# A change to a kernel

A Trainium2 kernel in raw Bass. Each change is traced through the code before it is run; then its result is given, and at the end why.

## The inputs

The reference program's inputs, by name, type and shape:

~~~text
x: float32 [8192, 64]
adj: float32 [8192, 8192]
L0_gnn_u: float32 [8192, 64]
L1_gnn_W: float32 [128, 64]
L1_gnn_b: float32 [64]
L2_gnn_W: float32 [64, 64]
L3_gnn_W: float32 [64, 128]
~~~

## The kernel

This version passes the check below.

~~~python
from contextlib import ExitStack
import concourse.bass as bass
from concourse import mybir
N = 8192
F = 64
P = 128
TILES = N // P
BLOCK_TILES = 8
BLOCKS = TILES // BLOCK_TILES
COLS = BLOCK_TILES * P
BANK = 512
BANKS = COLS // BANK
FEATS = BLOCK_TILES * F
CHUNK_TILES = 2
CHUNKS = 30
RING = 6
LOADS = CHUNKS // RING
CACHED = TILES - CHUNKS * CHUNK_TILES - 1
MIDDLE = CHUNKS // 2
SOURCE_BLOCKS = (2, 3, 1, 4, 5, 6, 0, 7)
SOURCES = [B * BLOCK_TILES + t for B in SOURCE_BLOCKS for t in range(BLOCK_TILES)]
APART = slice(2 * BLOCK_TILES - 1 - CACHED, 2 * BLOCK_TILES)
SINGLE, *KEPT = SOURCES[APART]
del SOURCES[APART]
BLOCK_AT = {next(i for i, J in enumerate(SOURCES) if J // BLOCK_TILES == B) // CHUNK_TILES: rank
            for rank, B in enumerate(SOURCE_BLOCKS)}
FIRST_ORDER = list(range(CHUNKS))
LATER_ORDER = [(n + RING) % CHUNKS for n in range(CHUNKS)]
BOTH_SUMMED = 14
SUMMED_TILES = ([(0, 1) if c < BOTH_SUMMED else (0,) for c in range(CHUNKS)],
                [() if c < BOTH_SUMMED else (1,) for c in range(CHUNKS)])
LAYERS = 4
P_DROP = 0.1
LN_EPS = 1e-5
L2_EPS = 1e-12
LEAST_DEGREE = 2.0 ** -100
HAS_SELF = (False, True, True, False)
HAS_TOP = (False, True, False, True)
SUMS_DEGREE = (True, True, False, False)
FIRST_STEPS, PROLOGUE_STEPS, EPILOGUE_STEPS = 2, 8, (8, 19, 8, 3)
EPILOGUE_ROOTS = (1, 2, 1, 0)
PROLOGUE_AT = {0: (0, 1), 3: (2,), 6: (3,), 10: (4,), 14: (5,), 18: (6,), 22: (7,)}
def place_of(layer, n):
    return n if layer % 2 == 0 else n * -1 + (BLOCKS - 1)
def tops_before(layer):
    return BLOCKS * sum(HAS_TOP[:layer])
def chunk_uses(layer, n, use):
    return layer * (BLOCKS * LOADS - 1) + 1 + n * LOADS + use
def gnn_stack(nc, x_in, stream_in, single_in, cached_in, u_in, w1_in, b1_in, w2_in, w3_in, x_out):
    fp32 = mybir.dt.float32
    ALU = mybir.AluOpType
    ACT = mybir.ActivationFunctionType
    X = mybir.AxisListType.X
    ctx = ExitStack()
    with ctx:
        def sbuf(name, shape):
            return ctx.enter_context(nc.sbuf_tensor(name, shape, fp32))
        def psum(name, shape):
            return ctx.enter_context(nc.psum_tensor(name, shape, fp32))
        def sem(name):
            return ctx.enter_context(nc.semaphore(name))
        x = sbuf("x", [P, TILES * F])
        h = [sbuf(f"h{i}", [P, TILES * F]) for i in range(2)]
        u = h[1]
        ring = [sbuf(f"ring{i}", [P, CHUNK_TILES * COLS]) for i in range(RING)]
        single = sbuf("single", [P, COLS])
        cache = sbuf("cache", [P, BLOCKS * CACHED * COLS])
        y_sb = sbuf("y_sb", [P, COLS])
        own_h = sbuf("own_h", [P, FEATS])
        own_hT = sbuf("own_hT", [P, COLS])
        row_sum = sbuf("row_sum", [P, COLS])
        ident = sbuf("ident", [P, P])
        ones = sbuf("ones", [P, 1])
        below = sbuf("below", [P, LAYERS, F])
        above = sbuf("above", [P, LAYERS, F])
        squares, z_sb = row_sum[:, 0:FEATS], row_sum[:, FEATS:2 * FEATS]
        early_squares, early_z = y_sb[:, 0:FEATS], y_sb[:, FEATS:2 * FEATS]
        mean = sbuf("mean", [P, BLOCK_TILES])
        to_root = sbuf("to_root", [P, 2 * BLOCK_TILES])
        rooted = sbuf("rooted", [P, 2 * BLOCK_TILES])
        inverse = sbuf("inverse", [P, 2 * BLOCK_TILES])
        inv_deg = sbuf("inv_deg", [P, BLOCK_TILES])
        degree = sbuf("degree", [P, TILES])
        deg_rsqrt = sbuf("deg_rsqrt", [P, TILES])
        Y = psum("Y", [P, COLS])
        HT = psum("HT", [P, COLS])
        Z = psum("Z", [P, FEATS])
        TOP = psum("TOP", [P, FEATS])
        DEG = psum("DEG", [P, BANK])
        x_loaded = [sem(f"x_loaded{i}") for i in range(4)]
        weights_loaded = sem("weights_loaded")
        weights_clear = sem("weights_clear")
        consts_ready = sem("consts_ready")
        chunk_loaded = [sem(f"chunk_loaded{i}") for i in range(RING)]
        single_loaded = sem("single_loaded")
        cache_loaded = sem("cache_loaded")
        chunk_multiplied = sem("chunk_multiplied")
        chunk_summed = sem("chunk_summed")
        half_summed = sem("half_summed")
        single_multiplied = sem("single_multiplied")
        rest_summed = sem("rest_summed")
        h_blocks = sem("h_blocks")
        own_h_ready = sem("own_h_ready")
        hT_done = sem("hT_done")
        hT_copied = sem("hT_copied")
        first_bank_done = sem("first_bank_done")
        y_copied = sem("y_copied")
        z_done = sem("z_done")
        root_asked = sem("root_asked")
        root_done = sem("root_done")
        dve_step = sem("dve_step")
        gp_step = sem("gp_step")
        out_stored = sem("out_stored")
        block = ctx.enter_context(nc.Block())
        def own(buf, b):
            return buf[:, bass.ds(b * FEATS, FEATS)]
        def by_tile(ap):
            return ap.rearrange("p (t f) -> p t f", f=F)
        def spread(ap):
            return ap.unsqueeze(2).to_broadcast([P, BLOCK_TILES, F])
        @block.sync
        def _(sp):
            def load_block(layer, n, b, first):
                blocks = layer * BLOCKS + n
                order = FIRST_ORDER if first else LATER_ORDER
                if first and 0 < layer <= 2:
                    sp.wait_ge(chunk_summed, layer * BLOCKS * CHUNKS + RING)
                    sp.wait_ge(rest_summed, 2 * layer * BLOCKS + 1)
                for i, c in enumerate(order):
                    if i == MIDDLE and not (first and layer > 0):
                        sp.wait_ge(single_multiplied, blocks + 1)
                        if layer == 0:
                            sp.wait_ge(rest_summed, 2 * n + 1)
                        sp.dma_start(single[:, :], single_in[b]).then_inc(single_loaded, 16)
                        if layer == 0:
                            sp.dma_start(cache[:, bass.ds(b * CACHED * COLS, CACHED * COLS)],
                                         cached_in[b]).then_inc(cache_loaded, 16)
                    if first and layer > 0 and i < RING:
                        continue
                    sp.wait_ge(chunk_multiplied, blocks * CHUNKS + i + 1)
                    if SUMS_DEGREE[layer] and (i < RING or SUMMED_TILES[layer][order[i - RING]]):
                        sp.wait_ge(chunk_summed, blocks * CHUNKS + i + 1)
                    sp.dma_start(ring[c % RING][:, :], stream_in[b, LATER_ORDER.index(c)]).then_inc(chunk_loaded[c % RING], 16)
            for layer in range(LAYERS):
                load_block(layer, 0, place_of(layer, 0), True)
                with sp.Fori(1, BLOCKS) as n:
                    load_block(layer, n, sp.snap(place_of(layer, n)), False)
        @block.gpsimd
        def _(gp):
            nc.gpsimd.memset(above[:, :, :], 0.0).then_inc(weights_clear, 1)
            nc.gpsimd.memset(ident[:, :], 0.0)
            nc.gpsimd.memset(ones[:, :], 1.0)
            nc.gpsimd.memset(below[:, 0, :], 0.0).then_inc(gp_step, 1)
            gp.wait_ge(gp_step, 1)
            nc.gpsimd.affine_select(out=ident[:, :], in_=ident[:, :], compare_op=ALU.not_equal, fill=1.0,
                                    base=0, pattern=[[-1, P]], channel_multiplier=1)
            nc.gpsimd.affine_select(out=below[:, 0, :], in_=below[:, 0, :], compare_op=ALU.not_equal,
                                    fill=1.0, base=0, pattern=[[-1, F]],
                                    channel_multiplier=1).then_inc(gp_step, 1)
            gp.wait_ge(gp_step, 2)
            nc.gpsimd.affine_select(out=below[:, 0, :], in_=below[:, 0, :], compare_op=ALU.not_equal,
                                    fill=1.0, base=-F, pattern=[[-1, F]],
                                    channel_multiplier=1).then_inc(consts_ready, 1)
            for layer in range(1, LAYERS):
                gp.wait_ge(h_blocks, (layer + 1) * BLOCKS)
                with gp.Fori(0, BLOCKS) as n:
                    b = gp.snap(place_of(layer, n))
                    gp.wait_ge(chunk_multiplied, (layer * BLOCKS + n) * CHUNKS + RING)
                    nc.gpsimd.tensor_copy(own_h[:, :], own(h[layer % 2], b)).then_inc(own_h_ready, 1)
                    if layer == LAYERS - 1:
                        gp.wait_ge(h_blocks, (layer + 1) * BLOCKS + n + 1)
                        gp.dma_start(x_out[:, bass.ds(b * FEATS, FEATS)], own(x, b)).then_inc(out_stored, 16)
            gp.wait_ge(out_stored, 16 * BLOCKS)
        @block.scalar
        def _(act):
            quarter = TILES * F // 4
            for q in (1, 0, 2, 3):
                part = slice(q * quarter, (q + 1) * quarter)
                act.dma_start(x[:, part], x_in[:, part]).then_inc(x_loaded[q], 16)
                act.dma_start(u[:, part], u_in[:, part]).then_inc(x_loaded[q], 16)
            act.wait_ge(weights_clear, 1)
            act.dma_start(above[0:F, 1, :], w1_in[0:F, :]).then_inc(weights_loaded, 16)
            act.dma_start(above[F:F + 1, 1, :], b1_in).then_inc(weights_loaded, 16)
            act.dma_start(above[0:F, 3, :], w3_in[0:F, :]).then_inc(weights_loaded, 16)
            for half in (slice(0, F), slice(F, 2 * F)):
                act.dma_start(below[half, 1, :], w1_in[F:2 * F, :]).then_inc(weights_loaded, 16)
                act.dma_start(below[half, 2, :], w2_in).then_inc(weights_loaded, 16)
                act.dma_start(below[half, 3, :], w3_in[F:2 * F, :]).then_inc(weights_loaded, 16)
            def root(number):
                act.wait_ge(root_asked, number)
                nc.scalar.activation(rooted[:, :], to_root[:, :], ACT.Sqrt).then_inc(root_done, 1)
            with act.Fori(0, BLOCKS) as n:
                root(n + 1)
            roots = BLOCKS
            for layer in range(LAYERS):
                with act.Fori(0, BLOCKS) as b:
                    if HAS_TOP[layer]:
                        act.wait_ge(hT_done, tops_before(layer) + b + 1)
                        for k in range(BANKS):
                            cols = slice(k * BANK, (k + 1) * BANK)
                            nc.scalar.copy(own_hT[0:F, cols], HT[0:F, cols]).then_inc(hT_copied, 1)
                    for k in range(BANKS):
                        if k < BANKS - 1:
                            act.wait_ge(first_bank_done, layer * BLOCKS + b + 1)
                        else:
                            act.wait_ge(chunk_multiplied, (layer * BLOCKS + b + 1) * CHUNKS + RING)
                        cols = slice(k * BANK, (k + 1) * BANK)
                        nc.scalar.copy(y_sb[:, cols], Y[:, cols]).then_inc(y_copied, 1)
                    for r in range(EPILOGUE_ROOTS[layer]):
                        root(roots + b * EPILOGUE_ROOTS[layer] + r + 1)
                roots += BLOCKS * EPILOGUE_ROOTS[layer]
        @block.tensor
        def _(pe):
            def multiply(h_now, tiles, first, last, place):
                done = []
                for k in range(BANKS):
                    for J, cols, half in tiles:
                        mm = nc.tensor.matmul(
                            Y[half * F:(half + 1) * F, k * BANK:(k + 1) * BANK],
                            h_now[:, J * F:(J + 1) * F], place(cols, k), start=first, stop=last)
                    done.append(mm)
                return done
            def fixed(buf, k):
                return buf[:, k * BANK:(k + 1) * BANK]
            def own_part(layer, n):
                pe.wait_ge(own_h_ready, (layer - 1) * BLOCKS + n + 1)
                for t in range(BLOCK_TILES):
                    cols = slice(t * P, (t + 1) * P)
                    if HAS_SELF[layer]:
                        nc.tensor.matmul(Y[0:F, cols], own_h[:, t * F:(t + 1) * F], ident[:, :],
                                         start=False, stop=False)
                if HAS_TOP[layer]:
                    for t in range(BLOCK_TILES):
                        cols = slice(t * P, (t + 1) * P)
                        mm = nc.tensor.matmul(HT[0:F, cols], own_h[:, t * F:(t + 1) * F], ident[:, :],
                                              start=True, stop=True)
                    mm.then_inc(hT_done, 1)
            def finish(layer, n):
                blocks = layer * BLOCKS + n
                pe.wait_ge(h_blocks, blocks + BLOCKS)
                if SUMS_DEGREE[layer]:
                    pe.wait_ge(chunk_summed, (blocks + 1) * CHUNKS + RING)
                    for t in range(BLOCK_TILES):
                        nc.tensor.matmul(DEG[:, t:t + 1], row_sum[:, t * P:(t + 1) * P], ones[:, :],
                                         start=True, stop=True)
                if HAS_TOP[layer]:
                    pe.wait_ge(hT_copied, (tops_before(layer) + n + 1) * BANKS)
                    for t in range(BLOCK_TILES):
                        nc.tensor.matmul(TOP[:, t * F:(t + 1) * F], own_hT[:, t * P:(t + 1) * P],
                                         above[:, layer, :], start=True, stop=True)
                pe.wait_ge(y_copied, (blocks + 1) * BANKS)
                for t in range(BLOCK_TILES):
                    mm = nc.tensor.matmul(Z[:, t * F:(t + 1) * F], y_sb[:, t * P:(t + 1) * P],
                                          below[:, layer, :], start=True, stop=True)
                mm.then_inc(z_done, 1)
            def one_block(layer, n, b, first):
                h_now = h[layer % 2]
                blocks = layer * BLOCKS + n
                if not (first and layer == 0):
                    pe.wait_ge(y_copied, blocks * BANKS)
                if first and layer > 0:
                    pe.wait_ge(h_blocks, (layer + 1) * BLOCKS - 1)
                for i, c in enumerate(FIRST_ORDER if first else LATER_ORDER):
                    rank = BLOCK_AT.get(c)
                    if first and layer == 0 and rank is not None:
                        pe.wait_ge(h_blocks, rank + 1)
                    elif first and rank == BLOCKS - 2:
                        pe.wait_ge(h_blocks, (layer + 1) * BLOCKS)
                    if i == 1 and not first:
                        finish(layer, n - 1)
                    elif i == 1 and layer > 0:
                        finish(layer - 1, BLOCKS - 1)
                    if i == MIDDLE:
                        pe.wait_ge(single_loaded, (layer * (BLOCKS - 1) + n + 1) * 16)
                        multiply(h_now, [(SINGLE, single, 1)], False, False,
                                 fixed)[-1].then_inc(single_multiplied, 1)
                        if layer == 0:
                            pe.wait_ge(cache_loaded, (n + 1) * 16)
                        for m, J in enumerate(KEPT):
                            def kept(_, k):
                                return cache[:, bass.ds((b * CACHED + m) * COLS + k * BANK, BANK)]
                            multiply(h_now, [(J, cache, 0)], False, False, kept)
                        if HAS_SELF[layer] or HAS_TOP[layer]:
                            own_part(layer, n)
                    pe.wait_ge(chunk_loaded[c % RING], chunk_uses(layer, n, i // RING) * 16)
                    buf = ring[c % RING]
                    tiles = [(SOURCES[c * CHUNK_TILES + k], buf[:, k * COLS:(k + 1) * COLS], k)
                             for k in range(CHUNK_TILES)]
                    done = multiply(h_now, tiles, i == 0, i == CHUNKS - 1, fixed)
                    done[-1].then_inc(chunk_multiplied, 1)
                done[0].then_inc(first_bank_done, 1)
            pe.wait_ge(consts_ready, 2)
            for layer in range(LAYERS):
                if layer == 1:
                    pe.wait_ge(weights_loaded, 9 * 16)
                one_block(layer, 0, place_of(layer, 0), True)
                with pe.Fori(1, BLOCKS) as n:
                    one_block(layer, n, pe.snap(place_of(layer, n)), False)
            finish(LAYERS - 1, BLOCKS - 1)
        @block.vector
        def _(dve):
            nc.vector.memset(mean[:, 0:1], 0.0).then_inc(chunk_multiplied, RING)
            nc.vector.memset(mean[:, 1:2], 0.0).then_inc(chunk_summed, RING)
            nc.vector.memset(mean[:, 2:3], 0.0).then_inc(single_multiplied, 1)
            nc.vector.memset(mean[:, 3:4], 0.0).then_inc(rest_summed, 1)
            nc.vector.memset(to_root[:, :], 1.0).then_inc(dve_step, 1)
            nc.vector.memset(own_hT[:, :], 0.0).then_inc(dve_step, 1)
            dve.wait_ge(dve_step, FIRST_STEPS)
            nc.vector.memset(own_hT[F:F + 1, :], 1.0).then_inc(consts_ready, 1)
            class Chain:
                def __init__(self, before):
                    self.before, self.steps = before, 0
                def __call__(self, instruction):
                    self.steps += 1
                    instruction.then_inc(dve_step, 1)
                    dve.wait_ge(dve_step, self.before + self.steps)
            def ask_roots(chain, roots):
                dve.wait_ge(root_done, roots)
            def add(chain, out, a, c):
                chain(nc.vector.tensor_tensor(out, a, c, ALU.add))
            def copy(chain, out, a):
                chain(nc.vector.tensor_scalar(out, a, 1.0, None, ALU.mult))
            def new_state(chain, xs, z):
                add(chain, z_sb, z, xs)
                copy(chain, xs, z_sb)
            def layer_norm(chain, hs, roots, scale=None, last=None, scratch=(z_sb, squares)):
                z, sq = scratch
                c3, s3 = by_tile(z), by_tile(sq)
                first = slice(0, BLOCK_TILES)
                chain(nc.vector.tensor_reduce(mean[:, :], c3, X, ALU.add))
                chain(nc.vector.scalar_tensor_tensor(out=c3, in0=spread(mean[:, :]), scalar=-1.0 / F, in1=c3,
                                                     op0=ALU.mult, op1=ALU.add))
                chain(nc.vector.tensor_tensor(sq, z, z, ALU.mult))
                chain(nc.vector.tensor_reduce(inverse[:, first], s3, X, ALU.add))
                nc.vector.tensor_scalar(to_root[:, first], inverse[:, first], 1.0 / F, LN_EPS, ALU.mult,
                                        ALU.add).then_inc(root_asked, 1)
                dve.wait_ge(root_done, roots)
                chain(nc.vector.reciprocal(inverse[:, first], rooted[:, first]))
                if scale is not None:
                    chain(scale(inverse[:, first]))
                done = nc.vector.scalar_tensor_tensor(out=by_tile(hs), in0=c3, scalar=0.0,
                                                      in1=spread(inverse[:, first]), op0=ALU.max, op1=ALU.mult)
                if last is None:
                    done.then_inc(h_blocks, 1)
                else:
                    chain(done)
                    last().then_inc(h_blocks, 1)
            def block_ended(count):
                dve.wait_ge(h_blocks, count)
            def prologue(n, chain):
                b = SOURCE_BLOCKS[n]
                dve.wait_ge(x_loaded[b // 2], 32)
                chain(nc.vector.tensor_copy(early_z, own(x, b)))
                layer_norm(chain, own(h[0], b), n + 1, scratch=(early_z, early_squares),
                           scale=lambda r: nc.vector.tensor_scalar(r, r, 1.0 / (1.0 - P_DROP), None, ALU.mult),
                           last=lambda: nc.vector.scalar_tensor_tensor(
                               out=own(h[0], b), in0=own(u, b), scalar=P_DROP, in1=own(h[0], b),
                               op0=ALU.is_ge, op1=ALU.mult))
                block_ended(n + 1)
            def sum_chunk(layer, n, i, c, before, after, halves, behind_rest):
                start = (layer * BLOCKS + n) * CHUNKS + RING
                dve.wait_ge(chunk_loaded[c % RING], chunk_uses(layer, n, i // RING) * 16)
                tiles = [ring[c % RING][:, k * COLS:(k + 1) * COLS] for k in SUMMED_TILES[layer][c]]
                if before == 0:
                    step = (nc.vector.tensor_tensor(row_sum[:, :], tiles[0], tiles[1], ALU.add)
                            if len(tiles) == 2 else nc.vector.tensor_copy(row_sum[:, :], tiles[0]))
                else:
                    if behind_rest:
                        dve.wait_ge(rest_summed, 2 * (layer * BLOCKS + n) + 3)
                    else:
                        dve.wait_ge(chunk_summed, start + before)
                    step = nc.vector.tensor_tensor(row_sum[:, :], row_sum[:, :], tiles[0], ALU.add)
                    if len(tiles) == 2:
                        step.then_inc(half_summed, 1)
                        dve.wait_ge(half_summed, n * (BOTH_SUMMED - 1) + halves + 1)
                        step = nc.vector.tensor_tensor(row_sum[:, :], row_sum[:, :], tiles[1], ALU.add)
                step.then_inc(chunk_summed, after - before)
            def sum_rest(layer, n, b, before):
                blocks = layer * BLOCKS + n
                dve.wait_ge(chunk_summed, blocks * CHUNKS + RING + before)
                if layer == 0:
                    dve.wait_ge(single_loaded, (n + 1) * 16)
                    dve.wait_ge(cache_loaded, (n + 1) * 16)
                kept = [cache[:, bass.ds((b * CACHED + m) * COLS, COLS)] for m in range(CACHED)]
                for m, tile in enumerate([single[:, :], kept[0]] if layer == 0 else kept[1:]):
                    if m:
                        dve.wait_ge(rest_summed, 2 * blocks + m + 1)
                    nc.vector.tensor_tensor(row_sum[:, :], row_sum[:, :], tile, ALU.add).then_inc(rest_summed, 1)
            def sum_tiles(layer, n, b, first):
                order = FIRST_ORDER if first else LATER_ORDER
                last = max(i for i, c in enumerate(order) if SUMMED_TILES[layer][c])
                before = halves = 0
                behind_rest = False
                for i, c in enumerate(order):
                    if i == MIDDLE:
                        sum_rest(layer, n, b, before)
                        behind_rest = True
                    if layer == 0 and first and i in PROLOGUE_AT:
                        for k in PROLOGUE_AT[i]:
                            prologue(k, Chain(FIRST_STEPS + k * PROLOGUE_STEPS))
                    if SUMMED_TILES[layer][c]:
                        after = CHUNKS if i == last else i + 1
                        sum_chunk(layer, n, i, c, before, after, halves, behind_rest)
                        behind_rest = False
                        halves += before > 0 and len(SUMMED_TILES[layer][c]) == 2
                        before = after
                dve.wait_ge(chunk_summed, (layer * BLOCKS + n + 1) * CHUNKS + RING)
            def epilogue(layer, n, b, chain, roots):
                blocks = layer * BLOCKS + n
                xs, hs = own(x, b), own(h[(layer + 1) % 2], b)
                z, z3, Z3, s3 = z_sb, by_tile(z_sb), by_tile(Z[:, :]), by_tile(squares)
                deg, rsq = (a[:, bass.ds(b * BLOCK_TILES, BLOCK_TILES)] for a in (degree, deg_rsqrt))
                lo, hi = slice(0, BLOCK_TILES), slice(BLOCK_TILES, 2 * BLOCK_TILES)
                dve.wait_ge(z_done, blocks + 1)
                if layer == 0:
                    copy(chain, deg, DEG[:, lo])
                    new_state(chain, xs, Z[:, :])
                    layer_norm(chain, hs, roots + 1)
                elif layer == 1:
                    chain(nc.vector.scalar_tensor_tensor(out=deg, in0=DEG[:, lo], scalar=1.0, in1=deg,
                                                         op0=ALU.add, op1=ALU.add))
                    chain(nc.vector.tensor_scalar(inv_deg[:, :], deg, 1.0, None, ALU.max))
                    chain(nc.vector.reciprocal(inv_deg[:, :], inv_deg[:, :]))
                    chain(nc.vector.tensor_tensor(z3, Z3, spread(inv_deg[:, :]), ALU.mult))
                    add(chain, z, TOP[:, :], z)
                    chain(nc.vector.scalar_tensor_tensor(out=squares, in0=z, scalar=0.0, in1=z,
                                                         op0=ALU.max, op1=ALU.mult))
                    chain(nc.vector.tensor_reduce(mean[:, :], s3, X, ALU.add))
                    chain(nc.vector.tensor_scalar(to_root[:, lo], mean[:, :], L2_EPS ** 2, None, ALU.max))
                    nc.vector.tensor_scalar(to_root[:, hi], deg, LEAST_DEGREE, None,
                                            ALU.max).then_inc(root_asked, 1)
                    dve.wait_ge(root_done, roots + 1)
                    chain(nc.vector.reciprocal(inverse[:, :], rooted[:, :]))
                    chain(nc.vector.scalar_tensor_tensor(out=rsq, in0=deg, scalar=0.0, in1=inverse[:, hi],
                                                         op0=ALU.is_gt, op1=ALU.mult))
                    chain(nc.vector.scalar_tensor_tensor(out=z3, in0=z3, scalar=0.0,
                                                         in1=spread(inverse[:, lo]), op0=ALU.max, op1=ALU.mult))
                    new_state(chain, xs, z)
                    layer_norm(chain, hs, roots + 2,
                               scale=lambda r: nc.vector.tensor_tensor(r, r, rsq, ALU.mult))
                elif layer == 2:
                    chain(nc.vector.tensor_tensor(z3, Z3, spread(rsq), ALU.mult))
                    new_state(chain, xs, z)
                    layer_norm(chain, hs, roots + 1)
                else:
                    chain(nc.vector.reciprocal(inv_deg[:, :], deg))
                    chain(nc.vector.tensor_tensor(z3, Z3, spread(inv_deg[:, :]), ALU.mult))
                    add(chain, z, TOP[:, :], z)
                    nc.vector.tensor_tensor(xs, z, xs, ALU.add).then_inc(h_blocks, 1)
            def one_block(layer, n, b, first, steps, roots):
                if SUMS_DEGREE[layer]:
                    sum_tiles(layer, n, b, first)
                chain = Chain(steps + n * EPILOGUE_STEPS[layer])
                epilogue(layer, n, b, chain, roots + n * EPILOGUE_ROOTS[layer])
                block_ended((layer + 1) * BLOCKS + n + 1)
                assert chain.steps == EPILOGUE_STEPS[layer], (layer, chain.steps)
            steps, roots = FIRST_STEPS + BLOCKS * PROLOGUE_STEPS, BLOCKS
            for layer in range(LAYERS):
                one_block(layer, 0, place_of(layer, 0), True, steps, roots)
                with dve.Fori(1, BLOCKS) as n:
                    one_block(layer, n, dve.snap(place_of(layer, n)), False, steps, roots)
                steps += BLOCKS * EPILOGUE_STEPS[layer]
                roots += BLOCKS * EPILOGUE_ROOTS[layer]
def kernel(x, adj, L0_gnn_u, L1_gnn_W, L1_gnn_b, L2_gnn_W, L3_gnn_W):
    import numpy as np
    import concourse.bacc as bacc
    from concourse.bass_utils import run_bass_kernel_spmd
    a = np.asarray(adj).reshape(P, BLOCKS, BLOCK_TILES, P, TILES).transpose(1, 4, 3, 2, 0)
    stream = a[:, SOURCES].reshape(BLOCKS, CHUNKS, CHUNK_TILES, P, COLS).transpose(0, 1, 3, 2, 4)
    stream = stream[:, LATER_ORDER]
    cached = a[:, KEPT].reshape(BLOCKS, CACHED, P, COLS).transpose(0, 2, 1, 3)
    arrays = {
        "x_in": np.asarray(x).reshape(P, TILES * F),
        "stream_in": stream.reshape(BLOCKS, CHUNKS, P, CHUNK_TILES * COLS),
        "single_in": a[:, SINGLE].reshape(BLOCKS, P, COLS),
        "cached_in": cached.reshape(BLOCKS, P, CACHED * COLS),
        "u_in": np.asarray(L0_gnn_u).reshape(P, TILES * F),
        "w1_in": np.asarray(L1_gnn_W),
        "b1_in": np.asarray(L1_gnn_b).reshape(1, F),
        "w2_in": np.asarray(L2_gnn_W),
        "w3_in": np.asarray(L3_gnn_W).T,
    }
    arrays = {name: np.ascontiguousarray(v) for name, v in arrays.items()}
    nc = bacc.Bacc("TRN2", target_bir_lowering=False, num_devices=1, dynamic_dma_scratch_size=2048)
    args = [nc.dram_tensor(name, v.shape, mybir.dt.from_np(v.dtype), kind="ExternalInput").ap()
            for name, v in arrays.items()]
    out = nc.dram_tensor("x_out", (P, TILES * F), mybir.dt.float32, kind="ExternalOutput").ap()
    gnn_stack(nc, *args, out)
    got = run_bass_kernel_spmd(nc, [arrays], core_ids=[0])
    return got.results[0]["x_out"].reshape(N, F)
~~~

## The check

Each version is built for the chip and then run in the instruction-level simulator with its race detector on. The run must end, and the outputs must be finite and agree with the reference within bounds. A version can fail by a data race, a semaphore race, a deadlock, NaN or inf, wrong values, a read of memory that it has not written, or a refusal by the build. The simulator fills memory that was never written with NaN and refuses most reads of bytes that still belong to an earlier tile.

## Change 1, to the kernel above

~~~diff
--- before.py
+++ after.py
@@ -268,7 +268,7 @@
                         pe.wait_ge(h_blocks, (layer + 1) * BLOCKS)
                     if i == 1 and not first:
                         finish(layer, n - 1)
-                    elif i == 1 and layer > 0:
+                    elif i == 2 and first and layer > 0:
                         finish(layer - 1, BLOCKS - 1)
                     if i == MIDDLE:
                         pe.wait_ge(single_loaded, (layer * (BLOCKS - 1) + n + 1) * 16)
~~~

### Trace

1. The diff has one hunk, in PE's `one_block`. In the first block of layers 1 to 3, `finish(layer - 1, BLOCKS - 1)` moves from the start of trip i=1 to the start of i=2. Chunk 1's matmuls now precede the DEG, TOP and Z matmuls. Buffers: Y, ring[1], h, row_sum, own_hT, y_sb, DEG, TOP and Z. Semaphores: `chunk_multiplied`, `z_done`, `chunk_loaded[1]`.

2. Is finish still called exactly once per block? With `not first`, i=1 takes the first branch, and the new `first` term excludes i=2. With first=True and layer 1, 2 or 3, only i=2 takes it. Layer 0's first block takes neither. The count is 7 + 1 per layer, with the call after the loop serving layer 3, so `z_done` still totals 32.

3. Could chunk 1 wait for data that depends on finish? Layer 1 waits `chunk_loaded[1]` at `chunk_uses(1,0,0)` = 39+1 = 40 loads. Layer 0 issues 8*5 = 40 to that slot, the last being chunk 1, since LATER_ORDER ends 0..5. Layer 2 needs 79 = 40+39, and layer 3 needs 118, each supplied by earlier layers. SP skips i<RING in these blocks, so this chunk is still resident. Those earlier loads wait on `chunk_multiplied` and `chunk_summed` of the old block, both reachable without the final finish. No cycle arises.

4. Is the h tile of chunk 1 complete before the last epilogue? SOURCES 2 and 3 are in block 2. Before i=0, PE waits `h_blocks` >= (layer+1)*8-1, which is 15 for layer 1, so seven epilogues are done. The missing block is place_of(layer-1, 7): 7 for layers 0 and 2, 0 for layer 1. Block 2 is already written, and the pending epilogue writes other columns. Chunk 22, where block 0 begins (index 48-4=44), still waits for 16, well after i=2.

5. Does Y lose anything that finish needs? `pe.wait_ge(y_copied, blocks * BANKS)` stands before i=0; for layer 1 it is 16, both banks of the last old block copied. Finish reads y_sb, not Y. ACT overwrites y_sb only after the new block's `first_bank_done`, incremented after i=29. PE's finish matmuls come earlier, and the Trainium skill's PSUM page says matmuls start and complete in program order. Y, HT, Z, TOP and DEG take 2+2+1+1+1 = 7 banks, so `start=True` on DEG, TOP or Z clears no Y bits in the middle of the accumulation.

6. What does the earlier second increment release? SP at i=7 waits for blocks*30+8, which now arrives before finish, and may reload ring[1] with chunk 7. PE has read chunk 1 by then, as `done[-1]` carries the increment. DVE's old reads: for layer 1, SP waited `chunk_summed` 240+6 = 246, which is the whole of layer 0; for layer 2, 486. Layer 1 skips the `chunk_summed` wait at i=7 because `SUMMED_TILES[1][1]` is (), so DVE has no layer 1 sum of chunk 1. Layers 2 and 3 sum nothing. The reload is ordered.

7. Could SP run further? Without i=2's increment, i=8 blocks at blocks*30+9, and PE reaches it only after finish has been issued. GpSimd waits `h_blocks` 16 in layer 1, which needs the epilogue following finish, then its `chunk_multiplied` threshold of 246, already met. ACT's `chunk_multiplied` threshold for the old block had to be met before PE's initial `y_copied` wait. Every `chunk_multiplied` increment past the initial one is PE's, in order, so no new source can meet a wait.

8. Are row_sum and own_hT still intact at the delayed finish? DVE queues the old epilogue before the new `sum_tiles`, and that epilogue waits `z_done` from this finish. Thus neither z_sb nor a new row sum can overwrite row_sum. ACT replaces own_hT only after the new `hT_done`, produced at i=15. Finish's own waits are 15 on `h_blocks`, 246 on `chunk_summed` and 16 on `y_copied` in layer 1, none dependent on the new block.

9. The riskiest new access is SP's early refill of ring[1]. It is closed for PE by `chunk_multiplied` at blocks*30+8, and for DVE by the `chunk_summed` wait of 246 or 486. Finish remains far ahead of own_part at i=15 and of the chunk 22 wait. The order change costs some overlap but no dependency; the forecast is a pass.

Verdict before the run: it passes the check (chance of passing: 96 in 100).

### Result

The version passed the check.

## Why change 1 passed

A near version failed with a data race:

~~~text
PsumBankConflict: PSUM bank conflict (core 0): PE WRITE(DEG) and the earlier DVE READ(DEG) both use PSUM bank 6, partitions 0-31, and nothing orders them: the earlier instruction is DVE instruction #546 and engine PE is only synchronized with DVE instructions through #545.
[cut]
~~~

From that version to this one:

~~~diff
--- before.py
+++ after.py
@@ -269,5 +269,5 @@
                     if i == 1 and not first:
                         finish(layer, n - 1)
-                    elif i == 4 and layer > 0:
+                    elif i == 2 and first and layer > 0:
                         finish(layer - 1, BLOCKS - 1)
                     if i == MIDDLE:
~~~

The easiest thing to break was how often `finish` runs. The `first` in `elif i == 2 and first and layer > 0:` limits the carried-over call to one per layer change. Later blocks take only `if i == 1 and not first:`.

The near version had `elif i == 4 and layer > 0:`. With `not first`, i=1 runs `finish(layer, n - 1)`, and i=4 then runs `finish(layer - 1, BLOCKS - 1)` again. For layer 1, n=1, that second call waits for `h_blocks` 15, `chunk_summed` 246 and `y_copied` 16, all long met. It rewrites DEG while the epilogue of layer 1, block 0 may be reading `DEG[:, lo]`. The message names PE's write and DVE's read of DEG in bank 6. That the read is this layer 1 one is likely, since the message does not say which read #546 is.

In the passing version each DEG write belongs to a new block. `pe.wait_ge(h_blocks, blocks + BLOCKS)` orders it behind the previous epilogue: `finish(1, 0)` waits for 16. The delay past chunk 1 is safe because Y is separate from DEG, TOP and Z, and the old row_sum and y_sb stay intact. The ordering rule comes from the message; the PSUM page of the Trainium skill also says that two engines in one bank and quadrant collide.

On a chip. No chip run of this version is shown, and a pass in the simulator leaves that open.

The trace in hindsight. The forecast was right. Step 2 decided it: the new `first` term keeps the calls at 32 in all, and this is just what the near version lacked. Steps 6 and 8 closed the early refill of ring[1] and the life of row_sum. The trace listed the finish waits (15, 246, 16) but did not spell out that the `h_blocks` wait also guards DEG against the previous DVE read. The pass settles the doubt about deadlock and refill order in the simulator. Delaying the call to i=4 with `first` kept is not run.

To carry over. When a pipelined tail call moves to another loop trip, check for every kind of block that it still runs once, since a repeated call finds its absolute semaphore thresholds already met and orders nothing.
